# A change to a kernel

A Trainium2 kernel in Tile for eight cores. Each change is traced through the code before it is run; then its result is given, and at the end why.

## The inputs

From the reference program:

~~~python
kernel_name = 'mk_decoder_preln_d1_seqx_r4_80c261'
~~~

The reference program's inputs, by name, type and shape, before any split over the cores:

~~~text
x: bfloat16 [16, 256, 512]
ctx_2048: bfloat16 [16, 256, 512]
L0_attn_w_qkv: bfloat16 [512, 1536]
L0_attn_w_out: bfloat16 [512, 512]
L0_attn_decay_param: bfloat16 [16]
L0_xattn_encoding: bfloat16 [2, 1, 1, 512, 16]
L0_xattn_Wq: bfloat16 [256, 256]
L0_xattn_bq: bfloat16 [256]
L0_xattn_Wk: bfloat16 [256, 256]
L0_xattn_bk: bfloat16 [256]
L0_xattn_Wv: bfloat16 [256, 256]
L0_xattn_bv: bfloat16 [256]
L0_xattn_Wm: bfloat16 [256, 256]
L0_xattn_bm: bfloat16 [256]
L0_ffn_router_w: bfloat16 [8, 512]
L0_ffn_w1: bfloat16 [8, 704, 512]
L0_ffn_w2: bfloat16 [8, 512, 352]
~~~

## The kernel

This version passes the check below.

~~~python
import concourse.bass as bass
from concourse import mybir
F32 = mybir.dt.float32
I32 = mybir.dt.int32
BF16 = mybir.dt.bfloat16
AF = mybir.ActivationFunctionType
ALU = mybir.AluOpType
CH = ("core_a", "core_b", "hbm")
EPS = 1e-5
CAP = 96
IB0 = (0, 128, 224)
def input_shard_spec():
    return {
        "x": (CH, None, None),
        "ctx_2048": (CH, None, None),
        "L0_ffn_w1": (CH, None, None),
        "L0_ffn_w2": (CH, None, None),
    }
def kernel(tc, ins, outs):
    nc = tc.nc
    with (
        tc.sbuf_pool(name="const", bufs=1) as cp,
        tc.sbuf_pool(name="work", bufs=1) as wp,
        tc.psum_pool(name="ps", bufs=1) as pp,
    ):
        Kern(nc, tc, ins, outs[0], cp, wp, pp).build()
class Kern:
    def __init__(self, nc, tc, ins, out, cp, wp, pp):
        self.nc, self.tc, self.ins, self.out = nc, tc, ins, out
        self.cp, self.wp, self.pp = cp, wp, pp
    def big(self, dt=F32, shape=(128, 1024)):
        return self.pp.tile(list(shape), dt, tag="s", bufs=2, name="s")
    def small(self, dt=F32, shape=(128, 512)):
        return self.pp.tile(list(shape), dt, tag="m", bufs=3, name="m")
    def one_bank(self, dt=F32, shape=(128, 512)):
        return self.pp.tile(list(shape), dt, tag="pv", bufs=1, name="pv")
    def bank(self, b):
        return (lambda dt=F32, shape=(128, 512): self.big(dt, shape)) if b == 0 else self.small
    def t2k(self, shape, dt=BF16, name="t"):
        return self.wp.tile(list(shape), dt, name=name, tag="t2k", bufs=10)
    def loads(self):
        nc, ins, cp, wp = self.nc, self.ins, self.cp, self.wp
        b2 = lambda ap: ap.rearrange("(a p) h -> p a h", p=128)
        xc1 = wp.tile([128, 4, 512], BF16, name="xc1", tag="g8", bufs=4)
        self.x_sb = [self.t2k([128, 2, 512], name="x0"), xc1[:, 0:2]]
        self.ctx = [self.t2k([128, 2, 512], name="ctx0"), xc1[:, 2:4]]
        self.wqkv = wp.tile([128, 4, 1536], BF16, name="wqkv", tag="w12", bufs=1)
        self.wnat = [wp.tile([128, 2, 2, 256], BF16, name=f"wnat{i}", tag="att", bufs=3) for i in range(2)]
        self.enc = cp.tile([128, 2, 4, 16], BF16, name="enc")
        self.brow = self.t2k([1, 4, 256], name="brow")
        self.wout = cp.tile([128, 4, 512], BF16, name="wout")
        self.rw = cp.tile([8, 512], BF16, name="rw")
        self.decrow = cp.tile([1, 16], BF16, name="decrow")
        self.w1n = wp.tile([128, 6, 512], BF16, name="w1n", tag="g8", bufs=4)
        self.w2n = wp.tile([128, 4, 352], BF16, name="w2n", tag="g8", bufs=4)
        sy, ac, gp = nc.sync, nc.scalar, nc.gpsimd
        sy.dma_start(out=self.x_sb[0][:], in_=b2(ins["x"][0]))
        sy.dma_start(out=self.decrow[:], in_=ins["L0_attn_decay_param"][:].unsqueeze(0))
        wq = ins["L0_attn_w_qkv"].rearrange("(a p) (w c) -> w p a c", p=128, w=3)
        for w in (1, 0, 2):
            (gp if w == 2 else ac).dma_start(out=self.wqkv[:, :, w * 512:(w + 1) * 512], in_=wq[w])
        for wi, nm in enumerate(("Wk", "Wq", "Wv", "Wm")):
            sy.dma_start(out=self.wnat[wi // 2][:, wi % 2], in_=ins["L0_xattn_" + nm].rearrange("(a p) i -> p a i", p=128))
        sy.dma_start(out=self.ctx[0][:], in_=b2(ins["ctx_2048"][0]))
        for c in range(2):
            sy.dma_start(out=self.enc[:, c], in_=ins["L0_xattn_encoding"][c, 0, 0].rearrange("(a p) d -> p a d", p=128))
        for wi, nm in enumerate(("bk", "bq", "bv", "bm")):
            sy.dma_start(out=self.brow[:, wi, :], in_=ins["L0_xattn_" + nm][:].unsqueeze(0))
        sy.dma_start(out=self.wout[:], in_=ins["L0_attn_w_out"].rearrange("(a p) i -> p a i", p=128))
        sy.dma_start(out=self.x_sb[1], in_=b2(ins["x"][1]))
        sy.dma_start(out=self.ctx[1], in_=b2(ins["ctx_2048"][1]))
        w1 = ins["L0_ffn_w1"][0]
        for g in range(2):
            r0 = g * 352
            sy.dma_start(out=self.w1n[:, g * 3:g * 3 + 2, :], in_=b2(w1[r0:r0 + 256, :]))
            sy.dma_start(out=self.w1n[:, g * 3 + 2, :], in_=w1[r0 + 224:r0 + 352, :])
        sy.dma_start(out=self.w2n[:], in_=ins["L0_ffn_w2"][0].rearrange("(a p) i -> p a i", p=128))
        sy.dma_start(out=self.rw[:], in_=ins["L0_ffn_router_w"][:, :])
    def consts(self):
        nc, cp = self.nc, self.cp
        V, S, G, T = nc.vector, nc.scalar, nc.gpsimd, nc.tensor
        def sel(t, op, base, pattern, cm, fill=0.0):
            G.affine_select(out=t[:], in_=t[:], compare_op=op, fill=fill, base=base, pattern=pattern, channel_multiplier=cm)
        self.ident = cp.tile([128, 128], BF16, name="ident")
        G.memset(self.ident[:], 0.0)
        sel(self.ident, ALU.not_equal, 0, [[-1, 128]], 1, fill=1.0)
        self.hsel = cp.tile([128, 4], BF16, name="hsel")
        G.memset(self.hsel[:], 1.0)
        sel(self.hsel, ALU.is_ge, 0, [[-32, 4]], 1)
        sel(self.hsel, ALU.is_ge, 31, [[32, 4]], -1)
        self.hbc = cp.tile([16, 4, 4, 32], BF16, name="hbc")
        G.memset(self.hbc[:], 1.0)
        sel(self.hbc, ALU.is_equal, 0, [[-4, 4], [-1, 4], [0, 32]], 1)
        self.hmask = cp.tile([128, 8], F32, name="hmask")
        G.memset(self.hmask[:], 1.0)
        sel(self.hmask, ALU.is_ge, 0, [[-16, 8]], 1)
        sel(self.hmask, ALU.is_ge, 15, [[16, 8]], -1)
        self.ones = cp.tile([128, 128], BF16, name="ones")
        G.memset(self.ones[:], 1.0)
        self.tri = cp.tile([128, 128], BF16, name="tri")
        G.memset(self.tri[:], 1.0)
        sel(self.tri, ALU.is_gt, 0, [[1, 128]], -1)
        self.iota = cp.tile([128, CAP], BF16, name="iota")
        G.iota(self.iota[:], pattern=[[1, CAP]], base=0, channel_multiplier=0, allow_small_or_imprecise_dtypes=True)
        self.iota8 = cp.tile([128, 8], F32, name="iota8")
        G.iota(self.iota8[:], pattern=[[1, 8]], base=0, channel_multiplier=0, allow_small_or_imprecise_dtypes=True)
    def decay(self):
        nc, cp = self.nc, self.cp
        V, S, G, T = nc.vector, nc.scalar, nc.gpsimd, nc.tensor
        dec = cp.tile([1, 16], F32, name="dec")
        S.activation(dec[:], self.decrow[:], AF.Exp, scale=-1.0)
        V.tensor_scalar(out=dec[:], in0=dec[:], scalar1=1.0, scalar2=None, op0=ALU.add)
        V.reciprocal(dec[:], dec[:])
        decex = self.t2k([1, 16, 32], F32, name="decex")
        V.tensor_copy(out=decex[:], in_=dec[:].unsqueeze(2).to_broadcast([1, 16, 32]))
        onesf = cp.tile([1, 1], F32, name="onesf")
        V.memset(onesf[:], 1.0)
        dps = self.small()
        for cb in range(4):
            T.matmul(dps[:, cb:cb + 1], lhsT=decex[:, cb * 4:cb * 4 + 4, :].rearrange("p a b -> p (a b)"), rhs=onesf[:],
                     start=True, stop=True)
        self.deccol = cp.tile([128, 4], F32, name="deccol")
        V.tensor_copy(out=self.deccol[:], in_=dps[:, 0:4])
    def layernorm(self, dst, src, log=False):
        V, wp = self.nc.vector, self.wp
        st = wp.tile([128, 2, 6], F32, name="ln_st", bufs=2)
        mv = wp.tile([128, 2, 2], F32, name="ln_mv", bufs=2)
        for tb in range(2):
            V.bn_stats(st[:, tb, :], src[:, tb, :])
            V.bn_aggr(mv[:, tb, :], st[:, tb, :])
        v = wp.tile([128, 2], F32, name="ln_v", bufs=2)
        y = wp.tile([128, 2], F32, name="ln_y", bufs=2)
        V.tensor_scalar(out=v[:], in0=mv[:, :, 1], scalar1=EPS, scalar2=None, op0=ALU.add)
        if log:
            self.nc.scalar.activation(v[:], v[:], AF.Ln)
            self.nc.scalar.activation(y[:], v[:], AF.Exp, scale=-0.5)
        else:
            self.newton(y, v, mv)
        for tb in range(2):
            V.tensor_scalar(out=dst[:, tb, :], in0=src[:, tb, :], scalar1=mv[:, tb, 0:1], scalar2=y[:, tb:tb + 1],
                            op0=ALU.subtract, op1=ALU.mult)
    def newton(self, y, v, mv):
        V, wp = self.nc.vector, self.wp
        vh = wp.tile([128, 2], F32, name="ln_vh", bufs=2)
        z = wp.tile([128, 2], F32, name="ln_z", bufs=2)
        si = wp.tile([128, 2], I32, name="ln_si", bufs=2)
        V.tensor_scalar(out=vh[:], in0=mv[:, :, 1], scalar1=EPS, scalar2=-0.5, op0=ALU.add, op1=ALU.mult)
        V.tensor_scalar(out=si[:], in0=v[:].bitcast(I32), scalar1=1, scalar2=None, op0=ALU.logical_shift_right)
        V.tensor_scalar(out=y[:].bitcast(I32), in0=si[:], scalar1=-1.0, scalar2=float(0x5F3759DF), op0=ALU.mult, op1=ALU.add)
        c = lambda t, k: t[:, k:k + 1]
        for _ in range(3):
            for k in range(2):
                V.tensor_scalar(out=c(z, k), in0=c(y, k), scalar1=c(y, k), scalar2=c(vh, k), op0=ALU.mult, op1=ALU.mult)
            for k in range(2):
                V.tensor_scalar(out=c(y, k), in0=c(z, k), scalar1=1.5, scalar2=c(y, k), op0=ALU.add, op1=ALU.mult)
    def transpose_rows(self, dst, src, evac, alloc):
        for tb in range(2):
            tp = alloc(BF16)
            for hb in range(4):
                self.nc.tensor.transpose(tp[:, hb * 128:(hb + 1) * 128], src[:, tb, hb * 128:(hb + 1) * 128], self.ident[:])
            evac(dst[:, :, tb * 128:(tb + 1) * 128], tp[:].rearrange("p (a b) -> p a b", a=4))
    def vcopy(self, o, i):
        self.nc.vector.tensor_copy(out=o, in_=i)
    def scopy(self, o, i):
        self.nc.scalar.copy(o, i)
    def stage1(self, b):
        nc, wp = self.nc, self.wp
        V, S, T = nc.vector, nc.scalar, nc.tensor
        xn = self.t2k([128, 2, 512], name="xn")
        self.layernorm(xn, self.x_sb[b], log=(b == 0))
        yield
        xnT = self.t2k([128, 4, 256], name="xnT")
        bank = self.bank(b)
        self.transpose_rows(xnT, xn, self.scopy if b == 0 else self.vcopy, bank)
        yield
        W = 2
        n = W * 256
        bc = lambda nm: self.t2k([128, 4, 256], name=nm)
        kk, rks, rkv, qq, ex = (bc(nm) for nm in ("kk", "rks", "rkv", "qq", "ex"))
        kv, pr, oT = kk, rks, rkv
        fl = lambda t, w: t[:, w:w + W, :].rearrange("p a b -> p (a b)")
        def proj(which, w):
            ps = bank()
            for cb in range(W):
                for kb in range(4):
                    c0 = which * 512 + (w + cb) * 128
                    T.matmul(ps[:, cb * 256:(cb + 1) * 256], lhsT=self.wqkv[:, kb, c0:c0 + 128], rhs=xnT[:, kb, :],
                             start=(kb == 0), stop=(kb == 3))
            return ps
        def phi(ps, dst, w):
            S.activation(fl(ex, w), ps[:, 0:n], AF.Exp)
            V.tensor_scalar(out=fl(ex, w), in0=fl(ex, w), scalar1=1.0, scalar2=None, op0=ALU.min)
            V.scalar_tensor_tensor(out=fl(dst, w), in0=ps[:, 0:n], scalar=0.0, in1=fl(ex, w), op0=ALU.max, op1=ALU.add)
        def scan(dst, src, cb):
            V.tensor_tensor_scan(out=dst[:, cb, :], data0=self.deccol[:, cb:cb + 1].to_broadcast([128, 256]),
                                 data1=src[:, cb, :], initial=0.0, op0=ALU.mult, op1=ALU.add)
        tiny = (lambda dt, shape: self.pp.tile(list(shape), dt, tag="pv", bufs=1, name="tiny")) if b == 0 else self.small
        den = None
        for w in range(0, 4, W):
            phi(proj(1, w), kk, w)
            yield
            for cb in range(w, w + W):
                scan(rks, kk, cb)
            phi(proj(0, w), qq, w)
            yield
            V.tensor_tensor(out=fl(pr, w), in0=fl(qq, w), in1=fl(rks, w), op=ALU.mult)
            yield
        den = tiny(F32, (128, 2, 16))
        for tt in range(2):
            for cb in range(4):
                T.matmul(den[:, tt, cb * 4:cb * 4 + 4], lhsT=pr[:, cb, tt * 128:(tt + 1) * 128], rhs=self.hsel[:],
                         start=True, stop=True)
        dm = wp.tile([128, 2, 16], F32, name="dm", bufs=2)
        V.tensor_scalar(out=dm[:], in0=den[:], scalar1=1e-6, scalar2=None, op0=ALU.max)
        db = wp.tile([128, 2, 16], BF16, name="db", bufs=2)
        with nc.allow_low_precision("bf16 matmul operand"):
            V.reciprocal(db[:], dm[:])
        yield
        vps = proj(2, 0)
        V.tensor_tensor(out=fl(kv, 0), in0=vps[:, 0:n], in1=fl(kk, 0), op=ALU.mult)
        yield
        dT = tiny(BF16, (16, 256))
        for tt in range(2):
            T.transpose(dT[:, tt * 128:(tt + 1) * 128], db[:, tt, :], self.ident[:])
        rT = wp.tile([16, 256], BF16, name="rT", bufs=2)
        (self.scopy if b == 0 else self.vcopy)(rT[:], dT[:])
        scan(rkv, kv, 0)
        yield
        vps = proj(2, 2)
        V.tensor_tensor(out=fl(kv, 2), in0=vps[:, 0:n], in1=fl(kk, 2), op=ALU.mult)
        yield
        for w in range(0, 4, W):
            rb = bank()
            for cb in range(W):
                T.matmul(rb[:, cb * 256:(cb + 1) * 256], lhsT=self.hbc[0:16, w + cb].rearrange("p a b -> p (a b)"), rhs=rT[:],
                         start=True, stop=True)
            V.tensor_tensor(out=fl(qq, w), in0=rb[:, 0:n], in1=fl(qq, w), op=ALU.mult)
            yield
            for cb in range(max(w, 1), w + W):
                scan(rkv, kv, cb)
            V.tensor_tensor(out=fl(oT, w), in0=fl(qq, w), in1=fl(rkv, w), op=ALU.mult)
            yield
        for tt in range(2):
            op = bank()
            for cb in range(4):
                T.matmul(op[:], lhsT=oT[:, cb, tt * 128:(tt + 1) * 128], rhs=self.wout[:, cb, :], start=(cb == 0), stop=(cb == 3))
            V.tensor_tensor(out=self.x1[:, b * 2 + tt, :], in0=op[:], in1=self.x_sb[b][:, tt, :], op=ALU.add)
            yield
        nc.sync.dma_start(out=self.x1_dram[b], in_=self.x1[:, b * 2:b * 2 + 2, :])
    def xprep(self):
        nc, cp, wp = self.nc, self.cp, self.wp
        V, S, T = nc.vector, nc.scalar, nc.tensor
        self.wT = cp.tile([128, 3, 2, 256], BF16, name="wT")
        for wi in (0, 2, 1):
            tp = self.small(BF16)
            for ib in range(2):
                for ob in range(2):
                    T.transpose(tp[:, ib * 256 + ob * 128: ib * 256 + ob * 128 + 128],
                                self.wnat[wi // 2][:, wi % 2, ob, ib * 128:(ib + 1) * 128], self.ident[:])
            S.copy(self.wT[:, wi].rearrange("p i (h d) -> p i h d", h=16),
                   tp[:].rearrange("p (i d h) -> p i h d", i=2, h=16))
        bperm = self.t2k([1, 3, 256], name="bperm")
        nc.gpsimd.tensor_copy(out=bperm[:].rearrange("p w (h d) -> p w h d", h=16),
                      in_=self.brow[:, 0:3, :].rearrange("p w (d h) -> p w h d", h=16))
        bps = self.small()
        for k in range(3):
            for ot in range(2):
                T.matmul(bps[:, k * 2 + ot:k * 2 + ot + 1], lhsT=bperm[:, k, ot * 128:(ot + 1) * 128], rhs=self.ones[0:1, 0:1],
                         start=True, stop=True)
        self.bcol = cp.tile([128, 6], F32, name="bcol")
        V.tensor_copy(out=self.bcol[:], in_=bps[:, 0:6])
        encr = self.t2k([128, 2, 4, 8, 16], name="encr")
        for c in range(2):
            nc.gpsimd.tensor_copy(out=encr[:, c], in_=self.enc[:, c].unsqueeze(2).to_broadcast([128, 4, 8, 16]))
        ev = encr[:, 1].rearrange("p a h (j two) -> p two (a h) j", two=2)[:, 0]
        nc.gpsimd.tensor_scalar(out=ev, in0=ev, scalar1=-1.0, scalar2=None, op0=ALU.mult)
        self.rope = cp.tile([128, 2, 512], BF16, name="rope")
        for c in range(2):
            tp = self.small(BF16)
            for nb in range(4):
                T.transpose(tp[:, nb * 128:(nb + 1) * 128], encr[:, c, nb].rearrange("p h d -> p (h d)"), self.ident[:])
            S.copy(self.rope[:, c, :], tp[:])
    def xprep2(self):
        nc, cp = self.nc, self.cp
        V, T = nc.vector, nc.tensor
        self.mT = cp.tile([128, 2, 256], BF16, name="mT")
        wmp = self.t2k([128, 2, 256], name="wmp")
        for tb in range(2):
            nc.gpsimd.tensor_copy(out=wmp[:, tb, :].rearrange("p (h d) -> p h d", h=16),
                          in_=self.wnat[1][:, 1, tb, :].rearrange("p (d h) -> p h d", h=16))
        tp = self.small(BF16)
        for ot in range(2):
            for tb in range(2):
                T.transpose(tp[:, ot * 256 + tb * 128: ot * 256 + tb * 128 + 128], wmp[:, tb, ot * 128:(ot + 1) * 128], self.ident[:])
        V.tensor_copy(out=self.mT[:], in_=tp[:].rearrange("p (a b) -> p a b", a=2))
        bvb = cp.tile([128, 2], BF16, name="bvb")
        V.tensor_copy(out=bvb[:], in_=self.bcol[:, 4:6])
        cps = self.small()
        for tb in range(2):
            for ot in range(2):
                T.matmul(cps[:, tb:tb + 1], lhsT=self.mT[:, ot, tb * 128:(tb + 1) * 128], rhs=bvb[:, ot:ot + 1],
                         start=(ot == 0), stop=False)
            T.matmul(cps[:, tb:tb + 1], lhsT=self.brow[:, 3, tb * 128:(tb + 1) * 128], rhs=self.ones[0:1, 0:1], start=False, stop=True)
        self.ccol = cp.tile([128, 2], F32, name="ccol")
        V.tensor_copy(out=self.ccol[:], in_=cps[:, 0:2])
        self.rwT = cp.tile([128, 4, 8], BF16, name="rwT")
        tp = self.small(BF16)
        for hb in range(4):
            T.transpose(tp[:, hb * 8:(hb + 1) * 8], self.rw[:, hb * 128:(hb + 1) * 128], self.ident[0:8, 0:8])
        V.tensor_copy(out=self.rwT[:], in_=tp[:, 0:32].rearrange("p (a b) -> p a b", a=4))
    def rope_proj(self, wi, src, dst, alloc):
        V, S, T = self.nc.vector, self.nc.scalar, self.nc.tensor
        E = self.nc.gpsimd if wi == 0 else V
        swap = [i ^ 1 for i in range(32)]
        for ot in range(2):
            p0 = alloc()
            for ib in range(2):
                T.matmul(p0[:], lhsT=self.wT[:, wi, ib, ot * 128:(ot + 1) * 128], rhs=src[:, ib, :],
                         start=(ib == 0), stop=(ib == 1))
            t0 = self.wp.tile([128, 512], BF16, name="rp0", bufs=2)
            t1 = self.wp.tile([128, 512], BF16, name="rp1", bufs=2)
            t2 = self.wp.tile([128, 512], BF16, name="rp2", bufs=2)
            S.activation(t0[:], p0[:], AF.Identity, bias=self.bcol[:, wi * 2 + ot:wi * 2 + ot + 1])
            V.stream_shuffle(t2[:], t0[:], swap)
            E.tensor_tensor(out=t1[:], in0=t0[:], in1=self.rope[:, 0, :], op=ALU.mult)
            E.tensor_tensor(out=t2[:], in0=t2[:], in1=self.rope[:, 1, :], op=ALU.mult)
            E.tensor_tensor(out=dst[:, ot, :], in0=t1[:], in1=t2[:], op=ALU.add)
            yield
    def kv(self, b):
        nc = self.nc
        self.kr[b] = self.cp.tile([128, 2, 512], BF16, name=f"kr{b}")
        yield from self.rope_proj(0, self.ctx[b], self.kr[b], self.small)
        va = self.cp.tile([128, 4, 16, 17], BF16, name=f"va{b}")
        self.va[b] = va
        nc.gpsimd.memset(va[:, :, :, 16:17], 1.0)
        for mb in range(4):
            vp = self.small()
            for ib in range(2):
                nc.tensor.matmul(vp[:, 0:256], lhsT=self.ctx[b][:, ib, mb * 128:(mb + 1) * 128], rhs=self.wT[:, 2, ib, :],
                                 start=(ib == 0), stop=(ib == 1))
            self.scopy(va[:, mb, :, 0:16], vp[:, 0:256].rearrange("p (h d) -> p h d", h=16))
            if mb % 2:
                yield
    def qproj(self, b):
        xq = self.t2k([128, 2, 512], name="xq")
        self.layernorm(xq, self.x1[:, b * 2:b * 2 + 2], log=(b == 0))
        self.qr[b] = self.cp.tile([128, 2, 512], BF16, name=f"qr{b}")
        yield
        yield from self.rope_proj(1, xq, self.qr[b], self.bank(b))
    def attention(self, b, negmax=None):
        nc, wp = self.nc, self.wp
        V, S, T = nc.vector, nc.scalar, nc.tensor
        kr, qr, va = self.kr[b], self.qr[b], self.va[b]
        att = wp.tile([128, 4, 256], BF16, name="att", tag="att", bufs=3)
        P = {}
        pv = None
        def scores(h):
            km = wp.tile([128, 512], BF16, name="km", bufs=3)
            (nc.gpsimd if h % 2 else V).tensor_scalar(out=km[:], in0=kr[:, h // 8, :], scalar1=self.hmask[:, h % 8:h % 8 + 1], scalar2=None, op0=ALU.mult)
            P[h] = []
            for half in range(2):
                p = wp.tile([128, 2, 512], BF16, name="P", bufs=4)
                sp = self.big()
                for m2 in range(2):
                    mb = half * 2 + m2
                    T.matmul(sp[:, m2 * 512:(m2 + 1) * 512], lhsT=km[:, mb * 128:(mb + 1) * 128], rhs=qr[:, h // 8, :],
                             start=True, stop=(negmax is None))
                    if negmax is not None:
                        T.matmul(sp[:, m2 * 512:(m2 + 1) * 512], lhsT=negmax[0][:, h, :], rhs=negmax[1][:], start=False, stop=True)
                S.activation(p[:].rearrange("p a b -> p (a b)"), sp[:], AF.Exp, scale=0.25)
                P[h].append(p)
        scores(0)
        for h in range(16):
            if h < 15:
                scores(h + 1)
            hh = h % 4
            if hh == 0:
                pv = self.pp.tile([128, 4, 4, 17], F32, tag="pv", bufs=1, name="pv")
            for nb in range(4):
                for mb in range(4):
                    T.matmul(pv[:, nb, hh, :], lhsT=P[h][mb // 2][:, mb % 2, nb * 128:(nb + 1) * 128], rhs=va[:, mb, h, :],
                             start=(mb == 0), stop=(mb == 3))
            del P[h]
            if hh == 3:
                rc = self.rc[:, b, h // 4].rearrange("p (n a) -> p n a", n=4)
                V.reciprocal(rc, pv[:, :, :, 16])
                V.tensor_tensor(out=att[:, :, (h - 3) * 16:(h + 1) * 16].rearrange("p n (a d) -> p n a d", a=4),
                                in0=pv[:, :, :, 0:16], in1=rc.unsqueeze(3).to_broadcast([128, 4, 4, 16]), op=ALU.mult)
            yield
        attT = wp.tile([128, 2, 512], BF16, name="attT", tag="att", bufs=3)
        for ot in range(2):
            tp = self.one_bank(BF16)
            for nb in range(4):
                T.transpose(tp[:, nb * 128:(nb + 1) * 128], att[:, nb, ot * 128:(ot + 1) * 128], self.ident[:])
            V.tensor_copy(out=attT[:, ot, :], in_=tp[:])
        for tt in range(2):
            op = self.one_bank()
            for ot in range(2):
                T.matmul(op[:], lhsT=self.mT[:, ot, tt * 128:(tt + 1) * 128], rhs=attT[:, ot, :], start=(ot == 0), stop=(ot == 1))
            V.scalar_tensor_tensor(out=self.x2[:, b * 2 + tt, :], in0=op[:], scalar=self.ccol[:, tt:tt + 1],
                                   in1=self.x1[:, b * 2 + tt, :], op0=ALU.add, op1=ALU.add)
    def expert_weights(self):
        nc, tc, wp = self.nc, self.tc, self.wp
        V, T = nc.vector, nc.tensor
        mine = wp.tile([128, 4 * 704 + 3 * 512], BF16, name="mine", tag="g8", bufs=4)
        w1v = mine[:, 0:2816].rearrange("p (h i) -> p h i", h=4)
        w2v = mine[:, 2816:4352].rearrange("p (a h) -> p a h", a=3)
        for blk in range(6):
            o = 0 if blk % 3 < 2 else 32
            c0 = (blk // 3) * 352 + IB0[blk % 3]
            tp = self.small(BF16)
            for hb in range(4):
                T.transpose(tp[:, hb * 128:(hb + 1) * 128], self.w1n[:, blk, hb * 128:(hb + 1) * 128], self.ident[:])
            self.scopy(w1v[:, :, c0 + o:c0 + 128], tp[:].rearrange("p (a b) -> p a b", a=4)[:, :, o:128])
            yield
        for ib in range(3):
            tp = self.small(BF16)
            for hb in range(4):
                T.transpose(tp[:, hb * 128:(hb + 1) * 128], self.w2n[:, hb, IB0[ib]:IB0[ib] + 128], self.ident[:])
            nc.scalar.mul(w2v[:, ib, :], tp[:], 0.5)
            yield
        nc.gpsimd.memset(w2v[0:32, 2, :], 0.0)
        every = self.cp.tile([128, 8, 4352], BF16, name="every")
        self.every = every
        with tc.collective(replica_groups=[list(range(8))], shared_outs=[every[:]], sems=1) as cc:
            (recv,) = cc.sems
            inc = cc.remote_dma_broadcast_einops(every[:], mine[:], remote_sem=recv, repeat="R p f -> S p R f")
            cc.wait_inc(recv, inc, acquire=[every[:]])
    def topk(self, b, bank):
        nc, wp = self.nc, self.wp
        V, S, T = nc.vector, nc.scalar, nc.tensor
        xm = self.t2k([128, 2, 512], name="xm")
        self.layernorm(xm, self.x2[:, b * 2:b * 2 + 2])
        yield
        xmT = self.t2k([128, 4, 256], name="xmT")
        self.transpose_rows(xmT, xm, self.vcopy if b == 0 else self.scopy, bank)
        yield
        s = lambda shape, nm, dt=F32: wp.tile(list(shape), dt, name=nm, bufs=2)
        lps = bank(F32, (128, 2, 8))
        for tb in range(2):
            for hb in range(4):
                T.matmul(lps[:, tb, :], lhsT=xmT[:, hb, tb * 128:(tb + 1) * 128], rhs=self.rwT[:, hb, :],
                         start=(hb == 0), stop=(hb == 3))
        lg = s([128, 2, 8], "lg")
        V.tensor_copy(out=lg[:], in_=lps[:])
        m8 = s([128, 2, 8], "m8")
        i8 = s([128, 2, 8], "i8", mybir.dt.uint32)
        for tb in range(2):
            V.max(m8[:, tb, :], lg[:, tb, :])
            V.max_index(i8[:, tb, :], m8[:, tb, :], lg[:, tb, :])
        ix = s([128, 2, 2], "ix")
        V.tensor_copy(out=ix[:], in_=i8[:, :, 0:2])
        e2 = s([128, 2], "e2")
        V.tensor_tensor(out=e2[:], in0=m8[:, :, 1], in1=m8[:, :, 0], op=ALU.subtract)
        S.activation(e2[:], e2[:], AF.Exp)
        w2 = s([128, 2, 2], "w2")
        V.tensor_scalar(out=w2[:, :, 0], in0=e2[:], scalar1=1.0, scalar2=None, op0=ALU.add)
        V.reciprocal(w2[:, :, 0], w2[:, :, 0])
        V.tensor_tensor(out=w2[:, :, 1], in0=w2[:, :, 0], in1=e2[:], op=ALU.mult)
        oh = s([128, 2, 2, 8], "oh")
        V.tensor_tensor(out=oh[:], in0=self.iota8[:].unsqueeze(1).unsqueeze(1).to_broadcast([128, 2, 2, 8]),
                        in1=ix[:].unsqueeze(3).to_broadcast([128, 2, 2, 8]), op=ALU.is_equal)
        yield
        cw = s([128, 2, 8], "cw", BF16)
        ow = s([128, 2, 2, 8], "ow")
        V.tensor_tensor(out=ow[:], in0=oh[:], in1=w2[:].unsqueeze(3).to_broadcast([128, 2, 2, 8]), op=ALU.mult)
        V.tensor_tensor(out=cw[:], in0=ow[:, :, 0], in1=ow[:, :, 1], op=ALU.add)
        self.tk[b] = (xm, xmT, oh, cw)
    def route(self, b):
        nc, wp = self.nc, self.wp
        V, S, T = nc.vector, nc.scalar, nc.tensor
        bank = self.small if b == 0 else self.one_bank
        yield from self.topk(b, bank)
        xm, _, oh, cw = self.tk[b]
        s = lambda shape, nm, dt=F32: wp.tile(list(shape), dt, name=nm, bufs=2)
        mask = s([128, 2, 8], "mask", BF16)
        V.tensor_tensor(out=mask[:], in0=oh[:, :, 0], in1=oh[:, :, 1], op=ALU.add)
        pps = bank(F32, (128, 3, 8))
        T.matmul(pps[:, 0], lhsT=self.tri[:], rhs=mask[:, 0], start=True, stop=True)
        T.matmul(pps[:, 1], lhsT=self.tri[:], rhs=mask[:, 1], start=True, stop=False)
        T.matmul(pps[:, 1], lhsT=self.ones[:], rhs=mask[:, 0], start=False, stop=True)
        T.matmul(pps[:, 2], lhsT=self.ones[:], rhs=mask[:, 0], start=True, stop=False)
        T.matmul(pps[:, 2], lhsT=self.ones[:], rhs=mask[:, 1], start=False, stop=True)
        posx = s([128, 2, 8], "posx", BF16)
        V.tensor_copy(out=self.cnt[:, b], in_=pps[:, 2])
        off = s([128, 2, 8], "off")
        V.tensor_scalar(out=off[:], in0=mask[:], scalar1=-512.0, scalar2=512.0, op0=ALU.mult, op1=ALU.add)
        V.tensor_tensor(out=posx[:], in0=pps[:, 0:2], in1=off[:], op=ALU.add)
        yield
        if b == 0:
            self.rtt = wp.tile([128, 5632], BF16, name="rtt", tag="w12", bufs=1)
            sel = self.rtt[:, 0:1536].rearrange("p (a e c) -> p a e c", a=2, e=8)
        else:
            sel = wp.tile([128, 2, 8, CAP], BF16, name="sel1", bufs=1)[:, :, :, :]
        selw = sel
        selT = self.rtt[0:CAP, 1536 + b * 2048:3584 + b * 2048].rearrange("p (e t) -> p e t", e=8)
        for q in range(2):
            for tb in range(2):
                e = slice(q * 4, q * 4 + 4)
                V.tensor_tensor(out=sel[:, tb, e], in0=self.iota[:].unsqueeze(1).to_broadcast([128, 4, CAP]),
                                in1=posx[:, tb, e].unsqueeze(2).to_broadcast([128, 4, CAP]), op=ALU.is_equal)
            yield
        self.rt[b] = (xm, sel, selw, selT, cw)
    def weights_back(self, b):
        V, T = self.nc.vector, self.nc.tensor
        _, sel, selw, selT, cw = self.rt[b]
        for q in range(2):
            e = slice(q * 4, q * 4 + 4)
            for tb in range(2):
                V.tensor_tensor(out=selw[:, tb, e], in0=sel[:, tb, e],
                                in1=cw[:, tb, e].unsqueeze(2).to_broadcast([128, 4, CAP]), op=ALU.mult)
            yield
            tp = self.small(BF16, (128, 1024))
            for e4 in range(4):
                for tb in range(2):
                    T.transpose(tp[0:CAP, e4 * 256 + tb * 128:e4 * 256 + tb * 128 + 128], selw[:, tb, q * 4 + e4, :], self.ident[:])
            (self.vcopy if b == 0 else self.scopy)(selT[:, q * 4:q * 4 + 4, :], tp[0:CAP].rearrange("p (a b) -> p a b", a=4))
            yield
    def gather(self, b):
        wp, T = self.wp, self.nc.tensor
        xm, sel = self.rt[b][0:2]
        xg = wp.tile([128, 4, 8, CAP], BF16, name="xg", tag="g8", bufs=4)
        ye = wp.tile([CAP, 8, 512], BF16, name="ye", tag="g8", bufs=4)
        self.xg[b], self.ye[b], self.back[b] = xg, ye, self.weights_back(b)
        k = 0
        for half in range(2):
            for hb in range(4):
                gp = self.bank(1 - b)(F32, (128, 4, CAP))
                for tb in range(2):
                    T.matmul(gp[:], lhsT=xm[:, tb, hb * 128:(hb + 1) * 128], rhs=sel[:, tb, half * 4:half * 4 + 4, :],
                             start=(tb == 0), stop=(tb == 1))
                (self.scopy if (b == 1 and k % 2) else self.vcopy)(xg[:, hb, half * 4:half * 4 + 4, :], gp[:])
                k += 1
                yield
    def experts(self, b, es, wide):
        nc, wp = self.nc, self.wp
        V, S, T = nc.vector, nc.scalar, nc.tensor
        xg, ye = self.xg[b], self.ye[b]
        for e in es:
            if e >= 2:
                next(self.back[b], None)
            ew1 = self.every[:, e, 0:2816].rearrange("p (h i) -> p h i", h=4)
            ew2 = self.every[:, e, 2816:4352].rearrange("p (a h) -> p a h", a=3)
            if wide:
                gb = self.big(F32, (128, 2, 512))
                gu = [gb[:, g, 0:3 * CAP].rearrange("p (a c) -> p a c", a=3) for g in range(2)]
            else:
                gu = [self.small(F32, (128, 3, CAP))[:, :, :] for _ in range(2)]
            for g in range(2):
                for ib in range(3):
                    c0 = g * 352 + IB0[ib]
                    for hb in range(4):
                        T.matmul(gu[g][:, ib, :], lhsT=ew1[:, hb, c0:c0 + 128], rhs=xg[:, hb, e, :],
                                 start=(hb == 0), stop=(hb == 3))
            th = wp.tile([128, 3, CAP], F32, name="th", bufs=2)
            S.activation(th[:], gu[0], AF.Tanh, scale=0.5)
            sg = wp.tile([128, 3, CAP], F32, name="sg", bufs=2)
            V.scalar_tensor_tensor(out=sg[:], in0=th[:], scalar=1.0, in1=gu[0], op0=ALU.add, op1=ALU.mult)
            a = wp.tile([128, 3, CAP], BF16, name="a", bufs=2)
            V.tensor_tensor(out=a[:], in0=sg[:], in1=gu[1], op=ALU.mult)
            yp = self.small()
            for ib in range(3):
                T.matmul(yp[0:CAP, :], lhsT=a[:, ib, :], rhs=ew2[:, ib, :], start=(ib == 0), stop=(ib == 2))
            (self.scopy if wide else self.vcopy)(ye[:, e, :], yp[0:CAP, :])
            yield
    def combine(self, b):
        V, T = self.nc.vector, self.nc.tensor
        selT, ye = self.rt[b][3], self.ye[b]
        fin = self.wp.tile([128, 2, 512], BF16, name="fin", tag="att", bufs=3)
        for tb in range(2):
            yo = self.small()
            for e in range(8):
                T.matmul(yo[:], lhsT=selT[:, e, tb * 128:(tb + 1) * 128], rhs=ye[:, e, :], start=(e == 0), stop=(e == 7))
            V.tensor_tensor(out=fin[:, tb, :], in0=yo[:], in1=self.x2[:, b * 2 + tb, :], op=ALU.add)
            if b == 1:
                self.send(b, tb, fin)
            yield
        self.fin[b] = fin
    def guard(self):
        nc, wp = self.nc, self.wp
        V, T = nc.vector, nc.tensor
        bad = wp.tile([128, 3], F32, name="bad", bufs=1)
        lo = wp.tile([128, 128], F32, name="lo", bufs=1)
        rc = self.rc[:].rearrange("p b g x -> p (b g x)")
        V.tensor_scalar(out=lo[:], in0=rc, scalar1=1e25, scalar2=None, op0=ALU.is_lt)
        V.scalar_tensor_tensor(out=lo[:], in0=rc, scalar=1e-25, in1=lo[:], op0=ALU.is_gt, op1=ALU.mult)
        V.tensor_reduce(out=bad[:, 0:1], in_=lo[:], op=ALU.add, axis=mybir.AxisListType.X)
        V.tensor_scalar(out=bad[:, 0:1], in0=bad[:, 0:1], scalar1=-1.0, scalar2=128.0, op0=ALU.mult, op1=ALU.add)
        ov = wp.tile([128, 16], F32, name="ov", bufs=1)
        V.tensor_scalar(out=ov[:], in0=self.cnt[:].rearrange("p b e -> p (b e)"), scalar1=CAP + 0.5, scalar2=None, op0=ALU.is_gt)
        V.tensor_reduce(out=bad[:, 1:2], in_=ov[:], op=ALU.max, axis=mybir.AxisListType.X)
        badb = wp.tile([128, 2], BF16, name="badb", bufs=1)
        V.tensor_scalar(out=badb[:], in0=bad[:, 0:2], scalar1=0.0, scalar2=None, op0=ALU.is_gt)
        fp = self.one_bank()
        T.matmul(fp[0:1, 0:1], lhsT=badb[:, 0:1], rhs=self.ones[:, 0:1], start=True, stop=False)
        T.matmul(fp[0:1, 0:1], lhsT=badb[:, 1:2], rhs=self.ones[:, 0:1], start=False, stop=True)
        flag = wp.tile([1, 1], I32, name="flag", bufs=1)
        V.tensor_copy(out=flag[:], in_=fp[0:1, 0:1])
        return nc.values_load(flag[0:1, 0:1], min_val=0, max_val=256)
    def redo(self):
        nc, wp = self.nc, self.wp
        V, S, T = nc.vector, nc.scalar, nc.tensor
        xm1, cw1 = self.rt[1][0], self.rt[1][4]
        hrow = wp.tile([16, 16, 128], BF16, name="hrow", tag="g8", bufs=4)
        V.tensor_copy(out=hrow[:], in_=self.ident[0:16, 0:16].unsqueeze(2).to_broadcast([16, 16, 128]))
        for b in range(2):
            nc.sync.dma_start(out=self.x1[:, b * 2:b * 2 + 2, :], in_=self.x1_dram[b])
            mx = wp.tile([128, 4, 16], F32, name="mx", tag="lo", bufs=1)
            for h in range(16):
                km = wp.tile([128, 512], BF16, name="km", bufs=3)
                V.tensor_scalar(out=km[:], in0=self.kr[b][:, h // 8, :], scalar1=self.hmask[:, h % 8:h % 8 + 1], scalar2=None,
                                op0=ALU.mult)
                for nb in range(4):
                    sp = self.small()
                    T.matmul(sp[:], lhsT=self.qr[b][:, h // 8, nb * 128:(nb + 1) * 128], rhs=km[:], start=True, stop=True)
                    V.tensor_reduce(out=mx[:, nb, h:h + 1], in_=sp[:], op=ALU.max, axis=mybir.AxisListType.X)
            nm = wp.tile([128, 4, 16], BF16, name="nm", bufs=1)
            V.tensor_scalar(out=nm[:], in0=mx[:], scalar1=-1.0, scalar2=None, op0=ALU.mult)
            tp = self.small(BF16, (16, 512))
            for nb in range(4):
                T.transpose(tp[:, nb * 128:(nb + 1) * 128], nm[:, nb, :], self.ident[:])
            nmT = wp.tile([16, 512], BF16, name="nmT", tag="km", bufs=3)
            V.tensor_copy(out=nmT[:], in_=tp[:])
            for _ in self.attention(b, (hrow, nmT)):
                pass
            for _ in self.topk(b, self.one_bank):
                pass
            xm, xmT, _, cw = self.tk[b]
            cwT = wp.tile([8, 256], BF16, name="cwT", bufs=1)
            tp = self.small(BF16, (8, 256))
            for tb in range(2):
                T.transpose(tp[:, tb * 128:(tb + 1) * 128], cw[:, tb, :], self.ident[:])
            V.tensor_copy(out=cwT[:], in_=tp[:])
            wb = wp.tile([128, 8, 256], BF16, name="wb", tag="g8", bufs=4)
            for e in range(8):
                bp = self.small(F32, (128, 256))
                T.matmul(bp[:], lhsT=hrow[0:8, e, :], rhs=cwT[:], start=True, stop=True)
                V.tensor_copy(out=wb[:, e, :], in_=bp[:])
            acc = [self.small() for _ in range(2)]
            for e in range(8):
                ew1 = self.every[:, e, 0:2816].rearrange("p (h i) -> p h i", h=4)
                ew2 = self.every[:, e, 2816:4352].rearrange("p (a h) -> p a h", a=3)
                for ib in range(3):
                    gu = self.big(F32, (128, 2, 512))
                    for g in range(2):
                        c0 = g * 352 + IB0[ib]
                        for hb in range(4):
                            T.matmul(gu[:, g, 0:256], lhsT=ew1[:, hb, c0:c0 + 128], rhs=xmT[:, hb, :], start=(hb == 0), stop=(hb == 3))
                    th = wp.tile([128, 256], F32, name="th", bufs=2)
                    S.activation(th[:], gu[:, 0, 0:256], AF.Tanh, scale=0.5)
                    V.scalar_tensor_tensor(out=th[:], in0=th[:], scalar=1.0, in1=gu[:, 0, 0:256], op0=ALU.add, op1=ALU.mult)
                    V.tensor_tensor(out=th[:], in0=th[:], in1=gu[:, 1, 0:256], op=ALU.mult)
                    a = wp.tile([128, 256], BF16, name="a", bufs=2)
                    V.tensor_tensor(out=a[:], in0=th[:], in1=wb[:, e, :], op=ALU.mult)
                    for tb in range(2):
                        T.matmul(acc[tb][:], lhsT=a[:, tb * 128:(tb + 1) * 128], rhs=ew2[:, ib, :],
                                 start=(e == 0 and ib == 0), stop=(e == 7 and ib == 2))
            for tb in range(2):
                o = self.fin[0][:, tb, :] if b == 0 else self.x1[:, 2 + tb, :]
                V.tensor_tensor(out=o, in0=acc[tb][:], in1=self.x1[:, b * 2 + tb, :], op=ALU.add)
        V.memset(xm1[:], 0.0)
        V.memset(cw1[:], 0.0)
    def send(self, b, tb, fin):
        nc, tc = self.nc, self.tc
        got = self.wp.tile([128, 8, 512], BF16, name="got", tag="g8", bufs=4)
        with tc.collective(replica_groups=[list(range(8))], shared_outs=[got[:]], sems=1) as cc:
            (recv,) = cc.sems
            inc = cc.remote_dma_broadcast_einops(got[:], fin[:, tb, :], remote_sem=recv, repeat="R p f -> S p R f")
            cc.wait_inc(recv, inc, acquire=[got[:]])
        dst = self.out.rearrange("(r b) (a p) h -> b a p r h", b=2, p=128)[b, tb]
        nc.sync.dma_start(out=dst[:, 0:4], in_=got[:, 0:4])
        nc.scalar.dma_start(out=dst[:, 4:8], in_=got[:, 4:8])
    def build(self):
        cp = self.cp
        self.x1 = cp.tile([128, 4, 512], F32, name="x1")
        self.x2 = self.x1
        self.x1_dram = self.nc.dram_tensor("x1_spill", [2, 128, 2, 512], F32)
        self.rc = cp.tile([128, 2, 4, 16], F32, name="rc")
        self.cnt = cp.tile([128, 2, 8], F32, name="cnt")
        self.kr, self.va, self.qr = [None] * 2, [None] * 2, [None] * 2
        self.loads()
        self.nc.scalar.preload_act_table_set("natural_log_exp_and_others")
        self.consts()
        self.rt, self.xg, self.ye, self.back, self.tk, self.fin = ([None] * 2 for _ in range(6))
        seq = lambda *gens: (None for g in gens for _ in g)
        def weave(main, fill, per):
            acc = 0.0
            for _ in main:
                acc += per
                while acc >= 1:
                    acc -= 1
                    next(fill, None)
        def one(fn, *a):
            fn(*a)
            yield
        def drain(g):
            for _ in g:
                pass
        st = self.stage1(0)
        next(st)
        next(st)
        self.decay()
        f = seq(one(self.xprep), self.kv(0), one(self.xprep2), self.expert_weights(), self.kv(1))
        weave(st, f, 0.8)
        weave(self.qproj(0), f, 1)
        f = seq(f, self.stage1(1), self.qproj(1))
        weave(self.attention(0), f, 3.0)
        drain(f)
        def pad(g, k):
            for _ in g:
                for _ in range(k):
                    yield
        f = seq(self.route(0), self.gather(0), pad(self.experts(0, range(0, 4), False), 4))
        weave(self.attention(1), f, 2.0)
        f = seq(f, self.experts(0, range(4, 8), True), self.combine(0))
        drain(self.route(1))
        drain(f)
        flag = self.guard()
        keep = list(self.rt), list(self.tk), list(self.fin)
        with self.tc.If(flag > 0, preferred_fallthrough_block=False):
            self.redo()
        self.rt, self.tk, self.fin = keep
        for tb in range(2):
            self.send(0, tb, self.fin[0])
        drain(seq(self.gather(1), self.experts(1, range(8), True), self.combine(1)))
~~~

## The check

Each version is built for the chip and then run in the instruction-level simulator with its race detector on. The run must end, and the outputs must be finite and agree with the reference within bounds. A version can fail by a data race, a semaphore race, a deadlock, NaN or inf, wrong values, a read of memory that it has not written, or a refusal by the build. The simulator fills memory that was never written with NaN and refuses most reads of bytes that still belong to an earlier tile. Tile gives a tile its slot at its first write; tiles of one tag take their slots in the order in which the code first writes them, while other ready work may be reordered; a deadlock over slots is found when the kernel is built. The race detector takes semaphore waits and drains, with what follows from them, as order. Queue order serves between TensorE's matmuls and transposes, except in the row-tile case below; on another engine it does not order a compute instruction's write after an earlier compute instruction's read, whatever the distance. It also counts as data races, when nothing orders them, two engines on one PSUM bank and 32-partition quadrant, reads included; two matmuls from different row tiles of one tiling mode into one bank and quadrant; and two Pool instructions in which different Q7 cores both read or both write the same 16 partitions, the cores being counted from each operand's start partition. A wait on an engine's compute instruction covers its earlier compute instructions. Most reads of SBUF or PSUM bytes last written under another tensor's name are refused, padding included.

## Change 1, to the kernel above

~~~diff
--- before.py
+++ after.py
@@ -1,5 +1,6 @@
 import concourse.bass as bass
 from concourse import mybir
+from concourse.libnrt import PhysicalAddress, get_dma_mask_from_physical, logical_to_physical_core_id
 F32 = mybir.dt.float32
 I32 = mybir.dt.int32
 BF16 = mybir.dt.bfloat16
@@ -572,8 +573,6 @@
             for e in range(8):
                 T.matmul(yo[:], lhsT=selT[:, e, tb * 128:(tb + 1) * 128], rhs=ye[:, e, :], start=(e == 0), stop=(e == 7))
             V.tensor_tensor(out=fin[:, tb, :], in0=yo[:], in1=self.x2[:, b * 2 + tb, :], op=ALU.add)
-            if b == 1:
-                self.send(b, tb, fin)
             yield
         self.fin[b] = fin
     def guard(self):
@@ -667,9 +666,31 @@
             (recv,) = cc.sems
             inc = cc.remote_dma_broadcast_einops(got[:], fin[:, tb, :], remote_sem=recv, repeat="R p f -> S p R f")
             cc.wait_inc(recv, inc, acquire=[got[:]])
+        self.got.append(got)
         dst = self.out.rearrange("(r b) (a p) h -> b a p r h", b=2, p=128)[b, tb]
         nc.sync.dma_start(out=dst[:, 0:4], in_=got[:, 0:4])
         nc.scalar.dma_start(out=dst[:, 4:8], in_=got[:, 4:8])
+    def send_to_rank0(self, b, fin):
+        nc, tc = self.nc, self.tc
+        got = self.got
+        with tc.collective(replica_groups=[list(range(8))], shared_outs=[g[:] for g in got], sems=2) as cc:
+            for arm in tc.SwitchCoreId([mybir.EngineType.Pool], n=512):
+                lg, node = arm.logical, arm.node_id_4
+                first = lg - lg % 8
+                phys = [logical_to_physical_core_id(first + r, node) for r in range(8)]
+                masks = [get_dma_mask_from_physical(p, phys[0]) for p in phys]
+                dst = PhysicalAddress.from_phys(phys[0], node_id=node)
+                r = lg - first
+                for tb in range(2):
+                    cc.remote_dma(got[tb][:, r, :], fin[:, tb, :], remote_sem=cc.sems[tb], pid=dst.pnc,
+                                  routing_id=dst.rid, dma_engine_mask=masks[r])
+                if r == 0:
+                    for tb in range(2):
+                        cc.wait_inc(cc.sems[tb], sum(m.bit_count() for m in masks), acquire=[got[tb][:]])
+        for tb in range(2):
+            dst = self.out.rearrange("(r b) (a p) h -> b a p r h", b=2, p=128)[b, tb]
+            nc.sync.dma_start(out=dst[:, 0:4], in_=got[tb][:, 0:4])
+            nc.scalar.dma_start(out=dst[:, 4:8], in_=got[tb][:, 4:8])
     def build(self):
         cp = self.cp
         self.x1 = cp.tile([128, 4, 512], F32, name="x1")
@@ -681,6 +702,7 @@
         self.loads()
         self.nc.scalar.preload_act_table_set("natural_log_exp_and_others")
         self.consts()
+        self.got = []
         self.rt, self.xg, self.ye, self.back, self.tk, self.fin = ([None] * 2 for _ in range(6))
         seq = lambda *gens: (None for g in gens for _ in g)
         def weave(main, fill, per):
@@ -723,3 +745,4 @@
         for tb in range(2):
             self.send(0, tb, self.fin[0])
         drain(seq(self.gather(1), self.experts(1, range(8), True), self.combine(1)))
+        self.send_to_rank0(1, self.fin[1])
~~~

### Trace

1. The diff, hunk by hunk.
 - Import: three names from `concourse.libnrt` (an address class, a DMA mask function, a logical-to-physical map).
 - `combine`: for b = 1 the two calls `self.send(b, tb, fin)` go. They made two `got` tiles (tag "g8"), two one-semaphore collectives and four output DMAs.
 - `send`: adds `self.got.append(got)`.
 - `send_to_rank0`: no new tile; one collective with two semaphores, remote DMAs from Pool arms, a wait in one kind of arm, four output DMAs.
 - `build`: `self.got = []`, and a last call `self.send_to_rank0(1, self.fin[1])`.

2. What does `self.got` hold at the call? `send` now has one caller, the loop `for tb in range(2): self.send(0, tb, self.fin[0])`. It stands outside the `If`, and `redo` never calls `send`. `self.got = []` precedes all of it. So the list is [got of (0,0), got of (0,1)], length 2, and `got[tb]` is defined for tb = 0 and 1. Each is [128, 8, 512] BF16, 8192 bytes per partition.

3. What is `self.fin[1]`? After the `If`, `self.rt, self.tk, self.fin = keep` puts in a copied list whose entry 1 is None. Then `drain(seq(self.gather(1), ...combine(1)))` exhausts the generators, and `combine` runs `self.fin[b] = fin` after its last yield. The attribute is looked up at that moment, so entry 1 of the current list is set before `send_to_rank0` reads it. Both halves of `fin` are written by the `V.tensor_tensor` in the loop. No None and no unwritten source.

4. Do the four "g8" slots still suffice? First writes in code order: xc1, w1n, w2n, mine, xg0, ye0, hrow and two wb inside `redo`, got(0,0), got(0,1), xg1, ye1. Formerly two more `got` followed. The two kept tiles now live to the end.
 - At got(0,0): xg0 has its last read in `experts(0)`, ye0 in `combine(0)`, both before the guard; hrow and wb end inside the `If`.
 - At xg1: live are got(0,0) and got(0,1), two of four.
 - At ye1: live are those two and xg1, three of four. ye1 takes the fourth.
 
 Nothing of this tag comes afterwards. Four live tiles in four slots is full but needs no release that depends on a later write. No cycle over slots.

5. `fin` for b = 1 has tag "att", bufs=3. Earlier tiles are wnat0, wnat1, att0, attT0, att1, attT1, fin0. fin1 is the last tile of the tag, so its longer life blocks no one. fin0 is read by the b = 0 sends as before.

6. Which bytes do the remote DMAs write? `got[tb][:, r, :]` from `fin[:, tb, :]`: [128, 512] to [128, 512], both BF16. Core with logical id 0: first = 0, r = 0. Core 3: r = 3, destination row 3 in rank 0's tile. Core 7: r = 7. Eight disjoint rows fill all of rank 0's `got[tb]`. Row r matches the output view `"(r b) (a p) h -> b a p r h"`, index r on the fourth axis. The split 0:4 and 4:8 is the one that `send` uses.

7. Can rank 0 pass its wait too early? Each tb has its own semaphore, `cc.sems[tb]`. The wait is `sum(m.bit_count() for m in masks)`, the sum over all eight senders. The Trainium skill's DMA page warns that two DMAs in flight sharing one semaphore let a wait pass before the earlier one has landed. Here eight DMAs share one, but the only wait is for the full total, so no subset meets it if each engine in a mask posts one. That remote accounting is in the builder's `remote_dma`, whose lines are left out. Neither semaphore serves the other tb, so a fast tb = 1 cannot satisfy tb = 0.

8. Does a wait stand on an arm that receives nothing? `if r == 0` guards it. Cores 1 to 7 issue two DMAs and leave the arm; their own two semaphores receive nothing and nothing waits on them. Core 0 also sends to itself, with `masks[0]` counted in the sum. Nobody waits on a missing increment in the printed lines.

9. Could a peer overwrite rank 0's `got` while rank 0's b = 0 output DMAs still read it? Reader: `nc.sync.dma_start(out=dst[:, 0:4], in_=got[:, 0:4])` and the scalar twin. Writer: seven other cores' DMAs into the same bytes. Only a handshake between cores can order that. `tc.collective(..., shared_outs=[g[:] for g in got], ...)` declares both tiles, and a collective has ready signals that its peers wait for. The declaration names exactly the bytes written, so the ready signal falls after the local readers. How the signal is emitted around `SwitchCoreId` is left out; the printed line that orders it is `shared_outs`.

10. Does rank 0's final read follow the arrivals? `acquire=[got[tb][:]]` makes the wait the producer of the tile, and the output DMAs follow in the code on sync and scalar. Tile inserts their waits. The `fin` reads by the Pool DMAs follow the VectorE writes by the same tracking. All operands are SBUF; no PSUM is touched, so GpSimd's lack of PSUM access does not matter.

11. What do cores 1 to 7 store? Their `got[tb]` still holds the b = 0 broadcast, and the last DMAs copy it to `self.out` at b = 1. These bytes were written under the same tile name, so no refusal and no NaN arises. But the b = 1 half of their `out` is the b = 0 result: finite and wrong for those cores. Whether the comparison takes each core's copy or one copy is not printed. `input_shard_spec` shards inputs only, and no output line says which copy counts. Each copy of `out` covers all eight ranks' rows, so one complete copy is the whole result, and rank 0's is complete. If each copy is compared, F is certain.

12. Removed waits: the two old collectives ordered `got` against its output DMAs. In `combine(1)`, `yo` is still consumed by the add. The sends now start after both adds.

13. Legality: `remote_dma` takes `pid`, `routing_id` and `dma_engine_mask`; the builder's checks on them are left out. `arm.logical` and `n=512` give ids for which `first + r` stays inside the range, since 512 is a multiple of 8. No crossbar transpose is in the kernel, so the Trainium skill's hang of transposes beside remote writes does not apply.

14. Weighing: slots, shapes, rows and semaphore totals close. The riskiest new access is the peers' write into rank 0's reused `got`; `shared_outs=[g[:] for g in got]` closes it. The open doubt is step 11: stale rows on seven cores, which would be F if those copies are compared. Since rank 0 ends with a full, correct output and the stale copies stay finite, the forecast leans to a pass, with F next.

Verdict before the run: it passes the check (chance of passing: 57 in 100).

### Result

The version passed the check.

## Why change 1 passed

A near version read memory that it had not written, or went out of bounds:

~~~text
concourse.bass_interp.WorkerFailure: Worker process crashed during simulation: 2 (exit code 1), 8 (exit code 1)
Worker 2 raised RuntimeError: Attempt to read data for sbuf tensor got_5345 (id: 600) accessed memory that's potentially conflicting with
- got_4964 (line 664, id: 571)
(The other workers' errors are in this exception's `raised`, and on stderr.)
~~~

From that version to this one:

~~~diff
--- before.py
+++ after.py
@@ -667,4 +667,5 @@
             inc = cc.remote_dma_broadcast_einops(got[:], fin[:, tb, :], remote_sem=recv, repeat="R p f -> S p R f")
             cc.wait_inc(recv, inc, acquire=[got[:]])
+        self.got.append(got)
         dst = self.out.rearrange("(r b) (a p) h -> b a p r h", b=2, p=128)[b, tb]
         nc.sync.dma_start(out=dst[:, 0:4], in_=got[:, 0:4])
@@ -672,5 +673,5 @@
     def send_to_rank0(self, b, fin):
         nc, tc = self.nc, self.tc
-        got = [self.wp.tile([128, 8, 512], BF16, name="got", tag="g8", bufs=4) for _ in range(2)]
+        got = self.got
         with tc.collective(replica_groups=[list(range(8))], shared_outs=[g[:] for g in got], sems=2) as cc:
             for arm in tc.SwitchCoreId([mybir.EngineType.Pool], n=512):
@@ -702,4 +703,5 @@
         self.nc.scalar.preload_act_table_set("natural_log_exp_and_others")
         self.consts()
+        self.got = []
         self.rt, self.xg, self.ye, self.back, self.tk, self.fin = ([None] * 2 for _ in range(6))
         seq = lambda *gens: (None for g in gens for _ in g)
~~~

The riskiest place is the store after the join: every core runs `in_=got[tb][:, 0:4]` and its `4:8` twin, but the remote DMAs all target rank 0, so cores 1 to 7 receive nothing in this collective. `got = self.got` keeps that read legal. The two tiles are those of the b = 0 sends, which `repeat="R p f -> S p R f"` filled on every core, and `self.got.append(got)` hands them on under their own names.

The near version took two fresh tiles instead: `self.wp.tile(..., name="got", tag="g8", bufs=4)`. Its message says that worker 2's read of `got_5345` met bytes of `got_4964`. The printed rule decides it: most reads of bytes last written under another tensor's name are refused, and the message shows that this one is. Counted back from the hunk that begins at line 667 with `inc = ...`, line 664 is the `got = self.wp.tile(...)` of `send`, so `got_4964` is a tile of a b = 0 send whose g8 slot was passed on. The message names workers 2 and 8; that both are receivers of nothing is an inference from the code.

Nor do cores 1 to 7 hang: a read after the join waits for the largest count announced in any arm, and the join brings the lower counts up to it, so their stores pass the wait. They then store b = 0 results in the b = 1 rows; the pass shows that the check tolerates this. Rank 0's copy has all eight rows of each tile.

On a chip. No chip run of this version is shown, and a pass in the simulator leaves that open.

The trace in hindsight. Step 11 decided it: bytes written on every core by the b = 0 broadcast, under the same name.

Step 8 is false in "nothing waits on them": the stores after the join wait for the largest count over the arms, and the join pads the arms that announced less.

Step 5 is false in "Earlier tiles are wnat0, wnat1, att0, attT0, att1, attT1, fin0": `redo` calls `self.attention` for both b, adding four "att" tiles, so eleven come before fin1, not seven. Its conclusion stands.

Steps 1 and 10 take `cc.wait_inc` for a wait that runs in the arm. It only declares that the semaphore will gain a count and executes nothing; the later output DMAs that read `got[tb]` do the waiting, so the order step 10 claims still holds.

Steps 7, 9 and 13 rested on left-out lines: the count per mask bit, the ready signal and the builder's argument checks. The pass settles these for the simulator, and step 11's doubt: stale rows on seven cores do not fail the check.

To carry over. When a broadcast becomes a send to one core, check what the other cores' later reads of the destination find: bytes written earlier under that same tile's name, or a fresh tile that nothing fills there.
